# A change to a kernel

A Trainium2 kernel in Tile for eight cores. Each change is traced through the code before it is run; then its result is given, and at the end why.

## The reference

~~~python
import numpy as np
import jax
import jax.numpy as jnp
def _softmax(x, axis=-1):
    return jax.nn.softmax(x, axis=axis)
def _gelu(x):
    return jax.nn.gelu(x, approximate=True)
def _silu(x):
    return jax.nn.silu(x)
def _sigmoid(x):
    return jax.nn.sigmoid(x)
def _layernorm(x, axis=-1, eps=1e-05):
    m = jnp.mean(x, axis=axis, keepdims=True)
    v = jnp.var(x, axis=axis, keepdims=True)
    return (x - m) / jnp.sqrt(v + eps)
def _scatter_add(tgt, idx, src, axis=0):
    return tgt.at[idx].add(src)
def _segment_sum(src, seg, n):
    return jax.ops.segment_sum(src, seg, n)
kernel_name = 'mk_seq_postln_d1_jaxref_r4_46268c'
def setup_float32(seed: int=0):
    np.random.seed(seed)
    _w = jnp.asarray
    def _L0_attn_setup():
        import jax, jax.numpy as jnp
        import numpy as np
        N_HEADS = 16
        def _alibi_causal_mask(T, n_heads, dtype):
            slopes = (1.0 / jnp.power(2.0, jnp.arange(1, n_heads + 1, dtype=dtype)))[:, None, None]
            idx = jnp.arange(T)
            rel = (idx[None, :] - idx[:, None]).astype(dtype)
            alibi = jnp.tril(rel)
            causal = jnp.where(idx[None, :] > idx[:, None], -jnp.inf, 0.0).astype(dtype)
            return (alibi + causal)[None, :, :] * slopes
        key = jax.random.key(0)
        ks = jax.random.split(key, 5)
        B, T, C = (2, 512, 256)
        scale = 0.02
        return {'x': jax.random.normal(ks[0], (B, T, C), dtype=jnp.float32), 'W_attn': jax.random.normal(ks[1], (C, 3 * C), dtype=jnp.float32) * scale, 'b_attn': jax.random.normal(ks[2], (3 * C,), dtype=jnp.float32) * scale, 'W_proj': jax.random.normal(ks[3], (C, C), dtype=jnp.float32) * scale, 'b_proj': jax.random.normal(ks[4], (C,), dtype=jnp.float32) * scale}
    _L0_attn_in = _L0_attn_setup()
    def _L0_ffn_setup():
        import jax, jax.numpy as jnp
        import numpy as np
        D_IN, D_HID = (256, 1024)
        def _ternary(key, shape):
            return jax.random.randint(key, shape, -1, 2).astype(jnp.float32)
        def _tlin(x, w, s):
            return jnp.einsum('bsi,oi->bso', x, w) * s
        key = jax.random.key(0)
        ks = jax.random.split(key, 12)
        inv = lambda fan: 1.0 / np.sqrt(fan).astype(np.float32)
        return {'x': jax.random.normal(ks[0], (4, 512, D_IN), dtype=jnp.float32), 'w1_w': _ternary(ks[1], (D_HID, D_IN)), 'w1_s': jax.random.uniform(ks[2], (D_HID,), dtype=jnp.float32) * inv(D_IN), 'w2_w': _ternary(ks[3], (D_HID, D_IN)), 'w2_s': jax.random.uniform(ks[4], (D_HID,), dtype=jnp.float32) * inv(D_IN), 'h1_w': _ternary(ks[5], (D_HID, D_HID)), 'h1_s': jax.random.uniform(ks[6], (D_HID,), dtype=jnp.float32) * inv(D_HID), 'h2_w': _ternary(ks[7], (D_HID, D_HID)), 'h2_s': jax.random.uniform(ks[8], (D_HID,), dtype=jnp.float32) * inv(D_HID), 'w3_w': _ternary(ks[9], (D_IN, D_HID)), 'w3_s': jax.random.uniform(ks[10], (D_IN,), dtype=jnp.float32) * inv(D_HID)}
    _L0_ffn_in = _L0_ffn_setup()
    _d = {'L0_attn_x': _L0_attn_in['x'], 'L0_attn_W_attn': _L0_attn_in['W_attn'], 'L0_attn_b_attn': _L0_attn_in['b_attn'], 'L0_attn_W_proj': _L0_attn_in['W_proj'], 'L0_attn_b_proj': _L0_attn_in['b_proj'], 'L0_ffn_w1_w': _L0_ffn_in['w1_w'], 'L0_ffn_w1_s': _L0_ffn_in['w1_s'], 'L0_ffn_w2_w': _L0_ffn_in['w2_w'], 'L0_ffn_w2_s': _L0_ffn_in['w2_s'], 'L0_ffn_h1_w': _L0_ffn_in['h1_w'], 'L0_ffn_h1_s': _L0_ffn_in['h1_s'], 'L0_ffn_h2_w': _L0_ffn_in['h2_w'], 'L0_ffn_h2_s': _L0_ffn_in['h2_s'], 'L0_ffn_w3_w': _L0_ffn_in['w3_w'], 'L0_ffn_w3_s': _L0_ffn_in['w3_s']}
    _x0 = _d['L0_attn_x']
    _d['L0_attn_x'] = jax.random.normal(jax.random.fold_in(jax.random.key(0), 1), (1, 4096, 256), dtype=_x0.dtype)
    del _x0
    return _d
def reference_float32(L0_attn_x, L0_attn_W_attn, L0_attn_b_attn, L0_attn_W_proj, L0_attn_b_proj, L0_ffn_w1_w, L0_ffn_w1_s, L0_ffn_w2_w, L0_ffn_w2_s, L0_ffn_h1_w, L0_ffn_h1_s, L0_ffn_h2_w, L0_ffn_h2_s, L0_ffn_w3_w, L0_ffn_w3_s):
    def _L0_attn_ref(x, W_attn, b_attn, W_proj, b_proj):
        import jax, jax.numpy as jnp
        import numpy as np
        N_HEADS = 16
        def _alibi_causal_mask(T, n_heads, dtype):
            slopes = (1.0 / jnp.power(2.0, jnp.arange(1, n_heads + 1, dtype=dtype)))[:, None, None]
            idx = jnp.arange(T)
            rel = (idx[None, :] - idx[:, None]).astype(dtype)
            alibi = jnp.tril(rel)
            causal = jnp.where(idx[None, :] > idx[:, None], -jnp.inf, 0.0).astype(dtype)
            return (alibi + causal)[None, :, :] * slopes
        B, T, C = x.shape
        H = N_HEADS
        D = C // H
        qkv = x @ W_attn + b_attn
        q, k, v = jnp.split(qkv, 3, axis=-1)
        q = q.reshape(B, T, H, D).transpose(0, 2, 1, 3)
        k = k.reshape(B, T, H, D).transpose(0, 2, 1, 3)
        v = v.reshape(B, T, H, D).transpose(0, 2, 1, 3)
        att = jnp.einsum('bhtd,bhsd->bhts', q, k) / jnp.sqrt(jnp.asarray(D, x.dtype))
        att = att + _alibi_causal_mask(T, H, x.dtype)[None]
        att = jax.nn.softmax(att, axis=-1)
        y = jnp.einsum('bhts,bhsd->bhtd', att, v)
        y = y.transpose(0, 2, 1, 3).reshape(B, T, C)
        return y @ W_proj + b_proj
    def _L0_ffn_ref(x, w1_w, w1_s, w2_w, w2_s, h1_w, h1_s, h2_w, h2_s, w3_w, w3_s):
        import jax, jax.numpy as jnp
        import numpy as np
        D_IN, D_HID = (256, 1024)
        def _ternary(key, shape):
            return jax.random.randint(key, shape, -1, 2).astype(jnp.float32)
        def _tlin(x, w, s):
            return jnp.einsum('bsi,oi->bso', x, w) * s
        h = jax.nn.silu(_tlin(x, w1_w, w1_s)) * _tlin(x, w2_w, w2_s)
        h = jax.nn.gelu(_tlin(h, h1_w, h1_s), approximate=False)
        h = jax.nn.gelu(_tlin(h, h2_w, h2_s), approximate=False)
        return _tlin(h, w3_w, w3_s)
    x = L0_attn_x
    x = _layernorm(x + _L0_attn_ref(x, L0_attn_W_attn, L0_attn_b_attn, L0_attn_W_proj, L0_attn_b_proj), axis=-1)
    x = _layernorm(x + _L0_ffn_ref(x, L0_ffn_w1_w, L0_ffn_w1_s, L0_ffn_w2_w, L0_ffn_w2_s, L0_ffn_h1_w, L0_ffn_h1_s, L0_ffn_h2_w, L0_ffn_h2_s, L0_ffn_w3_w, L0_ffn_w3_s), axis=-1)
    return x
_drawn_inputs = setup_float32
def setup_float32(seed=0):
    import zlib
    import numpy as np
    out = dict(_drawn_inputs(seed))
    spreads = {}
    factors = {'L0_attn_W_attn': 3.072,
     'L0_attn_b_attn': 7.598,
     'L0_attn_W_proj': 2.872,
     'L0_attn_b_proj': 2.899,
     'L0_ffn_w1_w': 8.0,
     'L0_ffn_w1_s': 8.0,
     'L0_ffn_w2_w': 8.0,
     'L0_ffn_w2_s': 8.0,
     'L0_ffn_h1_w': 8.0,
     'L0_ffn_h1_s': 8.0,
     'L0_ffn_h2_w': 8.0,
     'L0_ffn_h2_s': 8.0,
     'L0_ffn_w3_w': 8.0,
     'L0_ffn_w3_s': 8.0}
    for name, (base, spread) in spreads.items():
        noise = np.random.default_rng([zlib.crc32(name.encode()), seed]).standard_normal(out[name].shape)
        drawn = base * np.exp(spread * noise) if base else spread * noise
        out[name] = jnp.asarray(drawn.astype(out[name].dtype))
    for name, factor in factors.items():
        out[name] = (out[name] * factor).astype(out[name].dtype)
    return out
def setup_inputs():
    return {k: jnp.asarray(v).astype(jnp.bfloat16) for k, v in setup_float32(0).items()}
def reference(**inputs):
    out = reference_float32(**{k: v.astype(jnp.float32) for k, v in inputs.items()})
    return jax.tree.map(lambda v: v.astype(jnp.bfloat16), out)
~~~

## The kernel

This version passes the check below. Parts that the changes do not touch are left out, as marked.

~~~python
import contextlib
import ml_dtypes
import numpy as np
import concourse.bass as bass
import concourse.tile as tile
from concourse import mybir
BF = mybir.dt.bfloat16
F32 = mybir.dt.float32
ACT = mybir.ActivationFunctionType
ALU = mybir.AluOpType
T, C, H, D, HID = 4096, 256, 16, 16, 1024
NR = 8
# ... lines 13 to 15 left out
def _consts():
# ... lines 17 to 23 left out
    augq = np.zeros((128, 4, 512))
    kc = np.zeros((128, 8, 4))
    qc = np.zeros((NR, 128, 4))
    for g in range(4):
        for s in range(4):
# ... lines 29 to 34 left out
            augq[b : b + 2, g] = 1
            augq[b + 2, g] = -slope * ((i0 >> 4) << 4)
            augq[b + 3, g] = -slope * (i0 & 15)
# ... lines 38 to 48 left out
    bf = dict(ident=np.eye(128), mask=mask, augk=augk, augq=augq, sel=sel)
# ... lines 50 to 52 left out
def _head_banks(c, h):
    w = WIN[h]
    items = []
    for kb in range(8 * c + 8):
        a = max(0, 16 * (kb - 8 * c))
        b = 128 if w is None else min(128, 16 * (kb - 8 * c) + 16 + w // 8)
        if b > a:
            items.append((kb, a, b))
    wide = [x for x in items if x[0] < 8 * c]
    diag = {kb - 8 * c: (kb, a, b) for kb, a, b in items if kb >= 8 * c}
    order = (0, 1, 7, 2, 6, 3, 5, 4) if w is None else range(8)
    banks, cur, n = [], [], 0
    for kb, a, b in wide + [diag[t] for t in order]:
        if n + b - a > 512:
            banks.append((h, cur, n))
            cur, n = [], 0
        cur.append((kb, a, b, n))
        n += b - a
    banks.append((h, cur, n))
    return [(h, segs, n, [o for kb, a, b, o in segs if kb >= 8 * c]) for h, segs, n in banks]
def _runs(offs):
    offs = sorted(offs)
    runs = []
    while offs:
        best = [offs[0]]
        for o in offs[1:]:
            st = o - offs[0]
            r = [offs[0]]
            while r[-1] + st in offs:
                r.append(r[-1] + st)
            if len(r) > len(best):
                best = r
# ... lines 85 to 91 stand in the diff
        for s in range(4):
# ... lines 93 to 99 stand in the diff
        if o + st * ct <= 512:
            v = p[:, bi : bi + nb, o : o + st * ct]
            return v.rearrange("p b (k s) -> p b k s", s=st)[:, :, :, 0:16]
        lo = 512 - st * ct
        v = p[:, bi : bi + nb, lo:512]
        return v.rearrange("p b (k s) -> p b k s", s=st)[:, :, :, o - lo : o - lo + 16]
    x = ins["L0_attn_x"]
    out = outs[0]
    cst = {k: nc.inline_tensor(v, name="cst_" + k) for k, v in _consts().items()}
    with tc.tile_pool(name="per", bufs=1) as per:
        main = contextlib.ExitStack()
# ... lines 111 to 117 stand in the diff
        bcol = per.tile([128, 12], BF, name="bcol")
        bprow = per.tile([1, 256], BF, name="bprow")
        cprow = per.tile([1, 256], BF, name="cprow")
        wa = per.tile([128, 2, 768], BF, name="wa")
# ... lines 122 to 126 left out
        KT = per.tile([128, 4, T], BF, name="KT")
        QT = per.tile([128, 4, 512], BF, name="QT")
        V = per.tile([128, 32, 16, 18], BF, name="V")
        yT = per.tile([128, 4, 512], BF, name="yT")
        z32 = per.tile([128, 4, 256], F32, name="z32")
        zT = per.tile([128, 2, 512], BF, name="zT")
        w1T = per.tile([128, 2, HID], BF, name="w1T")
# ... lines 134 to 139 stand in the diff
        s3b = per.tile([128, 256], BF, name="s3b")
        res_e = per.tile([128, 770], BF, name="res_e")
        res_l = per.tile([128, 256], BF, name="res_l")
        sel = per.tile([128, 4, 128], BF, name="sel")
# ... lines 144 to 152 left out
        def open_pools(stack, p_bufs):
            return [
                stack.enter_context(p)
                for p in (
# ... lines 157 to 164 stand in the diff
        rot, small, ppool, sps, bgps, accps = open_pools(main, 6)
        xTs = {}
        def load_xT(sc):
            xTs[sc] = rot.tile([128, 2, 512], BF, name="xT", tag="xT", bufs=4)
            nc.sync.dma_start_transpose(out=xTs[sc][:], in_=xs[512 * sc : 512 * sc + 512, :])
# ... lines 170 to 173 left out
        def warm(k):
            ps = bgps.tile([128, 512], F32, name="bgw", tag="bg")
            for _ in range(k):
# ... lines 177 to 189 left out
        nc.sync.dma_start_transpose(out=xownT[:], in_=xownr[bass.ds(pid, 1)].rearrange("o q c -> (o q) c"))
# ... lines 191 to 193 left out
        nc.scalar.dma_start(out=augq[:, 0:1], in_=cst["augq"][:, 0:1, :])
        nc.sync.dma_start(out=qct[:], in_=cst["qc"][bass.ds(pid, 1)].rearrange("o p c -> (o p) c"))
        nc.sync.dma_start(out=mask[:], in_=cst["mask"][bass.ds(pid, 1)].rearrange("o p c -> (o p) c"))
        nc.scalar.dma_start(out=wa[:, :, 512:768], in_=wsrc[:, :, 512:768])
        nc.scalar.dma_start(out=augk[:, 1:4], in_=cst["augk"][:, 1:4, :])
        nc.scalar.dma_start(out=augq[:, 1:4], in_=cst["augq"][:, 1:4, :])
# ... lines 200 to 204 left out
        nc.sync.dma_start(out=xown[:], in_=xr[bass.ds(pid, 1)].rearrange("o u b c -> (o u) b c"))
# ... lines 206 to 214 left out
        nc.gpsimd.memset(V[:, 0:8, :, 16:17], 1.0)
        nc.gpsimd.memset(wp[:], 0.0)
        nc.gpsimd.memset(V[:, 8:32, :, 16:17], 1.0)
# ... lines 218 to 221 left out
        for q, nm in enumerate(("w1", "w2", "h1", "h2")):
# ... lines 223 to 226 left out
        for sc in range(4, 8):
            load_xT(sc)
        for nm, dst in (("w1", w1T), ("w2", w2T), ("h1", h1T), ("h2", h2T), ("w3", w3T)):
# ... lines 230 to 232 left out
            for q in range(0, rows, st):
                nc.sync.dma_start_transpose(out=dst[:, :, q : q + st], in_=wsrc[q : q + st, :])
        wkv = wk[:].rearrange("p k h d -> p k (h d)")
        wqv = wq[:].rearrange("p k h d -> p k (h d)")
        def k_evac(sc, g, ps):
            nc.vector.scalar_tensor_tensor(
                out=KT[:, g, 512 * sc : 512 * sc + 512], in0=ps, scalar=kc[:, sc, g : g + 1],
                in1=augk[:, g, :], op0=ALU.add, op1=ALU.add,
            )
        def u_K2(ch, g):
            def f():
                ps = sps.tile([128, 2, 512], F32, name="sc", tag="sc")
                for q in range(2):
                    for k in range(2):
                        nc.tensor.matmul(
                            ps[:, q, :], lhsT=wkv[:, k, 128 * g : 128 * g + 128], rhs=xTs[2 * ch + q][:, k, :],
                            start=(k == 0), stop=(k == 1),
                        )
                for q in range(2):
                    k_evac(2 * ch + q, g, ps[:, q, :])
            return 0.86, f, None
        def u_K(sc, g):
            def f():
                ps = bgps.tile([128, 512], F32, name="bg", tag="bg")
                for k in range(2):
                    nc.tensor.matmul(
                        ps[:], lhsT=wkv[:, k, 128 * g : 128 * g + 128], rhs=xTs[sc][:, k, :], start=(k == 0), stop=(k == 1)
                    )
                k_evac(sc, g, ps[:])
            return 0.45, f, None
        def u_V(sc):
            def f():
                ps = sps.tile([128, 4, 256], F32, name="scv", tag="sc")
                for b in range(4):
                    for k in range(2):
                        nc.tensor.matmul(
                            ps[:, b, :], lhsT=xTs[sc][:, k, 128 * b : 128 * b + 128], rhs=wa[:, k, 512:768],
                            start=(k == 0), stop=(k == 1),
# ... lines 271 to 277 stand in the diff
                    for k in range(2):
                        nc.tensor.matmul(
                            ps[:, b, :], lhsT=xTs[sc][:, k, 256 * hf + 128 * b : 256 * hf + 128 * b + 128],
# ... lines 281 to 287 stand in the diff
                ps = bgps.tile([128, 512], F32, name="bg", tag="bg")
                for k in range(2):
                    nc.tensor.matmul(
                        ps[:], lhsT=wqv[:, k, 128 * g : 128 * g + 128], rhs=xownT[:, k, :], start=(k == 0), stop=(k == 1)
                    )
                nc.vector.scalar_tensor_tensor(
                    out=QT[:, g, :], in0=ps[:], scalar=qc[:, g : g + 1], in1=augq[:, g, :], op0=ALU.add, op1=ALU.add
                )
            return 0.45, f, None
        def u_norm(col, src, n):
            box = []
            def f():
                sq = rot.tile([128, 4, 512], BF, name="sq", tag="sq", bufs=1)
                for gp in range(2):
                    v = src[:, 2 * gp : 2 * gp + 2, :]
                    nc.vector.tensor_tensor(out=sq[:, 2 * gp : 2 * gp + 2, :], in0=v, in1=v, op=ALU.mult)
                box.append(sq)
            def f2():
                ps = bgps.tile([128, 512], F32, name="bg", tag="bg")
                for g in range(4):
                    nc.tensor.matmul(ps[:], lhsT=sel[:, g, :], rhs=box[0][:, g, :], start=(g == 0), stop=(g == 3))
                nc.vector.tensor_reduce(out=nmx[:, col : col + 1], in_=ps[:], axis=mybir.AxisListType.X, op=ALU.max)
            return [(0.21, f, None), (1.05, f2, None)]
# ... lines 311 to 316 left out
        def u_consts():
            ps = bgps.tile([128, 256], F32, name="psk", tag="bg")
# ... lines 319 to 338 left out
        def u_proj(c):
            def f():
                ps = bgps.tile([128, 256], F32, name="psk", tag="bg")
                for g in range(4):
                    nc.tensor.matmul(
                        ps[:], lhsT=yT[:, g, 128 * c : 128 * c + 128], rhs=wp[:, g, :], start=(g == 0), stop=(g == 3)
                    )
                r = rot.tile([128, 256], F32, name="r1", tag="r1")
                nc.vector.tensor_tensor(out=r[:], in0=ps[:], in1=xown[:, c, :], op=ALU.add)
                mv, rstd = layernorm_stats(r[:])
                nc.vector.tensor_scalar(
                    out=z32[:, c, :], in0=r[:], scalar1=mv[:, 0:1], scalar2=rstd[:, 0:1], op0=ALU.subtract, op1=ALU.mult
                )
                zb = rot.tile([128, 256], BF, name="zb", tag="zb")
                nc.vector.tensor_copy(zb[:], z32[:, c, :])
                zbs[c] = zb
            return 0.45, f, None
        zbs = {}
        def u_zT(c):
            def f():
                ps = bgps.tile([128, 2, 128], BF, name="psx", tag="bg")
                for k in range(2):
                    nc.tensor.transpose(ps[:, k, :], zbs[c][:, 128 * k : 128 * k + 128], ident[:])
                nc.vector.tensor_copy(zT[:, :, 128 * c : 128 * c + 128], ps[:])
            return 0.2, f, None
        def ffn_units(t0, n, tailmode):
            hb = rot.tile([128, 8, 256], BF, name="hb", tag="fb", bufs=3)
            g1 = rot.tile([128, 8, 256], BF, name="g1", tag="fb", bufs=3)
            g2 = rot.tile([128, 8, 256], BF, name="g2", tag="fb", bufs=3)
            pre = rot.tile([128, 8, 256], F32, name="pre", tag="wn_h", bufs=1)
            per_bank = 512 // n
            gates = [[10**6] for _ in range(4)]
            units = []
            def do(dt, f):
                if tailmode:
                    f()
                else:
                    later.append((step[0] + dt, f))
            def fps():
                return sps.tile([128, 512], F32, name="psk", tag="sc")
            def group(w, src, kn, o0, evac, gate):
                box = []
                us = []
                allm = [(o, k) for o in range(per_bank) for k in range(kn)]
                for i in range(0, len(allm), 8):
                    def f(i=i):
                        if i == 0:
                            box.append(bgps.tile([128, per_bank, n], F32, name="psk", tag="bg"))
# ... lines 387 to 393 left out
                    us.append((len(allm[i : i + 8]) * n / 1950.0, f, gate if i == 0 else None) + ((1,) if i else ()))
                return us
# ... lines 396 to 399 left out
            def ua1(o0):
                def evac(ps):
                    th = rot.tile([128, 512], F32, name="th", tag="th")
# ... lines 403 to 405 left out
                    def fin():
                        nc.vector.scalar_tensor_tensor(out=pr, in0=tv, scalar=1.0, in1=pr, op0=ALU.add, op1=ALU.mult)
                        nc.gpsimd.tensor_tensor(out=pr, in0=pr, in1=bc(wsf[:, 0, :], o0), op=ALU.mult)
                        if o0 + per_bank == 8:
                            gates[0][0] = step[0] + 1
                    do(1, lambda: nc.scalar.activation(tv, pr, ACT.Tanh))
                    do(2, fin)
                return group(w1T, lambda k: zT[:, k, t0 : t0 + n], 2, o0, evac, None)
            def ua2(o0):
                def evac(ps):
                    nc.vector.tensor_tensor(out=sl(hb, o0), in0=ps, in1=sl(pre, o0), op=ALU.mult)
                    if o0 + per_bank == 8:
                        gates[1][0] = step[0] + 1
                return group(w2T, lambda k: zT[:, k, t0 : t0 + n], 2, o0, evac, gates[0])
            def ub(li, w, src, dst, o0):
                def evac(ps):
                    nc.vector.tensor_tensor(out=sl(pre, o0), in0=ps, in1=bc(wsf[:, li, :], o0), op=ALU.mult)
                    if o0 + per_bank == 8:
                        do(1, lambda: gelu(li, dst))
                return group(w, lambda k: src[:, k, :n], 8, o0, evac, gates[li])
            def gelu(li, dst):
                nc.scalar.activation(dst[:, :, :n], pre[:, :, :n], ACT.Gelu)
                gates[li + 1][0] = step[0] + 2
            def ua_tail(o):
                def f():
                    ps = sps.tile([128, 2, 512], F32, name="sc", tag="sc")
                    for q, w in ((0, w1T), (1, w2T)):
                        for k in range(2):
                            nc.tensor.matmul(
                                ps[:, q, 0:n], lhsT=w[:, k, 128 * o : 128 * o + 128], rhs=zT[:, k, t0 : t0 + n],
                                start=(k == 0), stop=(k == 1),
                            )
                    th = rot.tile([128, 512], F32, name="th", tag="th")
# ... lines 439 to 448 left out
            def ub_tail(li, w, src, dst, o):
                def f():
                    ps = fps()
                    for k in range(8):
                        nc.tensor.matmul(
                            ps[:, 0:n], lhsT=w[:, k, 128 * o : 128 * o + 128], rhs=src[:, k, :n], start=(k == 0), stop=(k == 7)
                        )
                    nc.scalar.activation(dst[:, o, :n], ps[:, 0:n], ACT.Gelu, scale=wsf[:, li, o : o + 1])
                return 0.45, f, None
            def uc(c):
                def f():
                    ps = bgps.tile([128, 256], F32, name="psk", tag="bg")
                    lo = 128 * c - t0
                    for k in range(8):
                        nc.tensor.matmul(ps[:], lhsT=g2[:, k, lo : lo + 128], rhs=w3T[:, k, :], start=(k == 0), stop=(k == 7))
                    r = rot.tile([128, 256], F32, name="r1", tag="r1")
# ... lines 465 to 473 left out
            if tailmode:
                units += [ua_tail(o) for o in range(8)]
                units += [ub_tail(1, h1T, hb, g1, o) for o in range(8)]
                units += [ub_tail(2, h2T, g1, g2, o) for o in range(8)]
            else:
# ... lines 479 to 482 left out
                for li, w, src, dst in ((1, h1T, hb, g1), (2, h2T, g1, g2)):
                    for o in range(0, 8, per_bank):
                        units += ub(li, w, src, dst, o)
            units += [uc(c) for c in range(t0 // 128, (t0 + n) // 128)]
            return units
        def kv_units(ch):
            us = []
            for sc in (2 * ch, 2 * ch + 1):
# ... lines 491 to 509 stand in the diff
            for k in range(max(map(len, mms))):
                for m in mms:
                    if k < len(m):
                        s, c, g, ps, bi, (kb, a, b, off) = m[k]
                        nc.tensor.matmul(
                            ps[:, bi, off : off + b - a], lhsT=KT[s : s + 32, g, 128 * kb : 128 * kb + 128],
                            rhs=QT[s : s + 32, g, 128 * c + a : 128 * c + b], start=True, stop=True,
                            tile_position=(s, 0), skip_group_check=True,
                        )
# ... lines 519 to 527 stand in the diff
                nc.scalar.activation(p[:, :, 0:n0], ps[:, :, 0:n0], ACT.Exp)
            elif n0 == 512 and n1:
                pf, sf = p[:].rearrange("p b n -> p (b n)"), ps[:].rearrange("p b n -> p (b n)")
                nc.scalar.activation(pf[:, 0 : n0 + n1], sf[:, 0 : n0 + n1], ACT.Exp)
            else:
                nc.scalar.activation(p[:, 0, 0:n0], ps[:, 0, 0:n0], ACT.Exp)
                if n1:
                    nc.scalar.activation(p[:, 1, 0:n1], ps[:, 1, 0:n1], ACT.Exp)
            same = len(banks) > 1 and banks[0][3] == banks[1][3]
            for bi in (0,) if same else range(len(banks)):
                nb = 2 if same else 1
                for o, st, ct in _runs(banks[bi][3]):
                    m = mask[:].unsqueeze(1).unsqueeze(1).to_broadcast([128, nb, ct, 16])
                    pv_ = p[:, bi : bi + nb, o : o + 16] if ct == 1 else None
                    if ct == 1:
                        pv_ = p[:, bi : bi + nb, o : o + 16].unsqueeze(2)
                    else:
# ... lines 545 to 580 stand in the diff
            den = rot.tile([128, 128], F32, name="den", tag="den")
            nc.vector.stream_shuffle(den[:], ysb[:], [16] * 32)
            rec = rot.tile([128, 128], F32, name="rec", tag="rec")
# ... lines 584 to 594 stand in the diff
        bg = []
        kvq = []
# ... lines 597 to 636 stand in the diff
                    e[1]()
            def finish_group():
                while bg and len(bg[0]) > 3:
                    bg.pop(0)[1]()
            def pop_bg(budget):
                if bg and len(bg[0]) > 3:
                    cst_, f = bg.pop(0)[:2]
                    f()
                    return budget - cst_
                while urgent and urgent[0][0] <= step[0]:
                    budget -= urgent[0][1]
                    urgent.pop(0)[2]()
                    return budget
                q = kvq if kvq else bg
                if q and budget > 0.2 and (q[0][2] is None or q[0][2][0] <= step[0]):
                    cst_, f = q.pop(0)[:2]
                    f()
                    budget -= cst_
                return budget
            def flush():
                while bg or later:
                    run_later()
# ... lines 659 to 709 stand in the diff
                cc.remote_dma_broadcast_einops(
                    early_all[:], res_e[:], remote_sem=cc.sems[0], repeat="R p f -> S p R f"
                )
                for u in ffn_units(384, 128, True):
                    u[1]()
                cc.remote_dma_broadcast_einops(
                    late_all[:], res_l[:], remote_sem=cc.sems[1], repeat="R p f -> S p R f"
                )
                cc.wait_inc(cc.sems[0], 16, acquire=[early_all[:]])
                cc.wait_inc(cc.sems[1], 16, acquire=[late_all[:]])
            for b in range(3):
                nc.sync.dma_start(out=ov[:, b], in_=early_all[:, :, 256 * b : 256 * b + 256])
            nc.sync.dma_start(out=ov[:, 3], in_=late_all[:])
            cnt = bgps.tile([128, 8], F32, name="cnt", tag="bg")
            nc.tensor.matmul(cnt[0:1, :], lhsT=onec[:], rhs=early_all[:, :, 768], start=True, stop=True)
# ... lines 725 to 727 left out
        main.close()
        def guarded():
            nonlocal rot, small, ppool, sps, bgps, accps
            with contextlib.ExitStack() as stack:
# ... lines 732 to 738 stand in the diff
                bpb = ppool.tile([128, 256], BF, name="bpb")
                wpn = ppool.tile([128, 2, 256], BF, name="wpn")
                Y = ppool.tile([128, 256], F32, name="Y")
                nc.sync.dma_start(out=qp[:], in_=cst["rowidx"][:, :])
# ... lines 743 to 753 left out
                def transposed(dst, src):
                    ps = bgps.tile([128, 2, 128], BF, name="psx", tag="bg")
                    for k in range(2):
                        nc.tensor.transpose(ps[:, k, :], src[:, 128 * k : 128 * k + 128], ident[:])
                    nc.vector.tensor_copy(dst, ps[:])
                orows = out.rearrange("o t c -> (o t) c")
                with tc.For_i(0, 32, 1) as qb:
                    rows = bass.ds(qb * 128, 128)
                    xq = rot.tile([128, 256], BF, name="xq", tag="xq")
                    nc.sync.dma_start(out=xq[:], in_=xs[rows, :])
                    xqT = rot.tile([128, 2, 128], BF, name="xqT", tag="xqT")
                    transposed(xqT[:], xq)
                    ps = sps.tile([128, 4, 128], F32, name="sq4", tag="sc")
# ... lines 767 to 772 left out
                    qT = rot.tile([128, 4, 128], BF, name="qT", tag="qT")
# ... lines 774 to 776 left out
                    nc.sync.dma_start(out=S[:], in_=cst["keyidx"][:, :].to_broadcast([128, 4096]))
                    nc.vector.tensor_scalar(
                        out=M[:], in0=S[:], scalar1=qp[:, 0:1], scalar2=-1e30, op0=ALU.is_gt, op1=ALU.mult
                    )
                    nc.vector.tensor_scalar(out=qp[:], in0=qp[:], scalar1=128.0, scalar2=None, op0=ALU.add)
                    for h in range(16):
                        g, b = h // 4, 32 * (h % 4)
                        for j in range(4):
                            ps = sps.tile([128, 2, 512], F32, name="sc", tag="sc")
                            for q in range(2):
                                nc.tensor.matmul(
                                    ps[:, q, :], lhsT=qT[b : b + 32, g, :],
                                    rhs=KT[b : b + 32, g, 1024 * j + 512 * q : 1024 * j + 512 * q + 512],
                                    start=True, stop=True, tile_position=(b, 0),
                                )
                            cols = slice(1024 * j, 1024 * j + 1024)
                            nc.vector.tensor_tensor(
                                out=S[:, cols], in0=ps[:].rearrange("p b n -> p (b n)"), in1=M[:, cols], op=ALU.add
                            )
# ... lines 796 to 802 stand in the diff
                            pT = rot.tile([128, 8, 128], BF, name="pT", tag="pT")
                            for k in range(8):
                                kb = 8 * k8 + k
                                nc.tensor.transpose(tp[:, k, :], P[:, 128 * kb : 128 * kb + 128], ident[:])
                            nc.vector.tensor_copy(pT[:], tp[:])
                            for k in range(8):
                                kb = 8 * k8 + k
                                nc.tensor.matmul(
                                    ya[:, 0:17], lhsT=pT[:, k, :], rhs=V[:, kb, h, 0:17], start=(kb == 0), stop=(kb == 31)
# ... lines 812 to 817 left out
                    yb = rot.tile([128, 256], BF, name="yb", tag="yb")
                    nc.vector.tensor_tensor(out=yb[:], in0=Y[:], in1=bv[:], op=ALU.add)
                    ybT = rot.tile([128, 2, 128], BF, name="ybT", tag="xqT")
                    transposed(ybT[:], yb)
                    ps = bgps.tile([128, 256], F32, name="psk", tag="bg")
                    for k in range(2):
                        nc.tensor.matmul(ps[:], lhsT=ybT[:, k, :], rhs=wpn[:, k, :], start=(k == 0), stop=(k == 1))
                    r = rot.tile([128, 256], F32, name="r1", tag="r1")
# ... lines 826 to 832 left out
                    zb = rot.tile([128, 256], BF, name="zb", tag="zb")
                    nc.vector.tensor_copy(zb[:], z32[:, 0, :])
                    transposed(zT[:, :, 0:128], zb)
                    for u in ffn_units(0, 128, True):
# ... lines 837 to 841 left out
~~~

## The check

Each version is built for the chip and then run in the instruction-level simulator with its race detector on. The run must end, and the outputs must be finite and agree with the reference within bounds. A version can fail by a data race, a semaphore race, a deadlock, NaN or inf, wrong values, a read of memory that it has not written, or a refusal by the build. The simulator fills memory that was never written with NaN and refuses most reads of bytes that still belong to an earlier tile. Tile gives a tile its slot at its first write; tiles of one tag take their slots in the order in which the code first writes them, while other ready work may be reordered; a deadlock over slots is found when the kernel is built.

## Change 1, to the kernel above

~~~diff
--- before.py
+++ after.py
@@ -85,7 +85,7 @@
         runs.append((best[0], best[1] - best[0] if len(best) > 1 else 16, len(best)))
         offs = [o for o in offs if o not in best]
     return runs
-def _tiles(c, g):
+def _steps(c, g):
     per = [_head_banks(c, 4 * g + s) for s in range(4)]
     order = []
     for k in range(max(map(len, per))):
@@ -93,7 +93,11 @@
             if k < len(per[s]):
                 order.append(per[s][k])
     order.sort(key=lambda b: -b[2])
-    return [order[i : i + 2] for i in range(0, len(order), 2)]
+    steps = []
+    while order:
+        steps.append([t for t in (order[0:2], order[2:4], order[4:5]) if t])
+        order = order[5:]
+    return steps
 def kernel(tc: tile.TileContext, ins: dict, outs: list) -> None:
     nc = tc.nc
     def bass_strided(p, bi, nb, o, st, ct):
@@ -111,7 +115,6 @@
         ident = per.tile([128, 128], BF, name="ident")
         mask = per.tile([128, 16], BF, name="mask")
         augk = per.tile([128, 4, 512], BF, name="augk")
-        augq = per.tile([128, 4, 512], BF, name="augq")
         qct = per.tile([128, 4], F32, name="qct")
         kc = per.tile([128, 8, 4], F32, name="kc")
         qc = per.tile([128, 4], F32, name="qc")
@@ -134,6 +137,8 @@
         w2T = per.tile([128, 2, HID], BF, name="w2T")
         h1T = per.tile([128, 8, HID], BF, name="h1T")
         h2T = per.tile([128, 8, HID], BF, name="h2T")
+        early_all = per.tile([128, 8, 770], BF, name="early_all")
+        augq = early_all[:].rearrange("p r c -> p (r c)")[:, 0:2048].rearrange("p (g n) -> p g n", g=4)
         w3T = per.tile([128, 8, C], BF, name="w3T")
         ws = per.tile([128, 4, 8], BF, name="ws")
         wsf = per.tile([128, 3, 8], F32, name="wsf")
@@ -157,8 +162,8 @@
                     tc.tile_pool(name="rot", bufs=2),
                     tc.tile_pool(name="small", bufs=4),
                     tc.tile_pool(name="pp", bufs=p_bufs),
-                    tc.tile_pool(name="sps", bufs=3, space=bass.MemoryType.PSUM),
-                    tc.tile_pool(name="bgps", bufs=1, space=bass.MemoryType.PSUM),
+                    tc.tile_pool(name="sps", bufs=2, space=bass.MemoryType.PSUM),
+                    tc.tile_pool(name="bgps", bufs=2, space=bass.MemoryType.PSUM),
                     tc.tile_pool(name="accps", bufs=1, space=bass.MemoryType.PSUM),
                 )
             ]
@@ -271,7 +276,7 @@
                         )
                 nc.scalar.copy(out=V[:, 4 * sc : 4 * sc + 4, :, 0:16], in_=ps[:].rearrange("p b (h d) -> p b h d", d=16))
             return 0.86, f, None
-        def u_V1(sc, hf):
+        def u_V1(sc, hf, on_act=False):
             def f():
                 ps = bgps.tile([128, 2, 256], F32, name="bgv", tag="bg")
                 for b in range(2):
@@ -281,7 +286,11 @@
                             rhs=wa[:, k, 512:768], start=(k == 0), stop=(k == 1),
                         )
                 kb = 4 * sc + 2 * hf
-                nc.vector.tensor_copy(V[:, kb : kb + 2, :, 0:16], ps[:].rearrange("p b (h d) -> p b h d", d=16))
+                dst, sv = V[:, kb : kb + 2, :, 0:16], ps[:].rearrange("p b (h d) -> p b h d", d=16)
+                if on_act:
+                    nc.scalar.copy(out=dst, in_=sv)
+                else:
+                    nc.vector.tensor_copy(dst, sv)
             return 0.45, f, None
         def u_Q(g):
             def f():
@@ -491,19 +500,24 @@
                 us += [u_V1(sc, 0), u_V1(sc, 1)] + [u_K(sc, g) for g in range(4)]
             return us
         seq = []
+        steps = []
         for c in range(4):
             for g in range(4):
-                ts = _tiles(c, g)
-                for i, t in enumerate(ts):
-                    seq.append((c, g, t, i == 0, i == len(ts) - 1))
+                ss = _steps(c, g)
+                for i, ts in enumerate(ss):
+                    steps.append((c, g, list(range(len(seq), len(seq) + len(ts))), i == len(ss) - 1))
+                    seq += [(c, g, t) for t in ts]
         pt = {}
         spend = {}
         accs = {}
         def qk(*idx):
             mms = []
             for i in idx:
-                c, g, banks, _, _ = seq[i]
-                ps = sps.tile([128, 2, 512], F32, name="sc", tag="sc")
+                c, g, banks = seq[i]
+                if len(banks) == 2:
+                    ps = sps.tile([128, 2, 512], F32, name="sc", tag="sc")
+                else:
+                    ps = sps.tile([128, 1, 512], F32, name="s1", tag="s1", bufs=1)
                 spend[i] = ps
                 for bi, (h, segs, n, _) in enumerate(banks):
                     mms.append([(32 * (h % 4), c, g, ps, bi, seg) for seg in segs])
@@ -519,9 +533,12 @@
             for i in idx:
                 ex(i)
         def ex(i):
-            c, g, banks, _, _ = seq[i]
+            c, g, banks = seq[i]
             ps = spend.pop(i)
-            p = ppool.tile([128, 2, 512], BF, name="p", tag="p")
+            if len(banks) == 2:
+                p = ppool.tile([128, 2, 512], BF, name="p", tag="p")
+            else:
+                p = ppool.tile([128, 1, 512], BF, name="p1", tag="p1", bufs=3)
             n0 = banks[0][2]
             n1 = banks[1][2] if len(banks) > 1 else 0
             if n0 == n1:
@@ -545,36 +562,27 @@
                         pv_ = bass_strided(p, bi, nb, o, st, ct)
                     nc.gpsimd.tensor_tensor(out=pv_, in0=pv_, in1=m, op=ALU.mult)
             pt[i] = p
-        def pv(idx, fill):
-            groups = []
+        def pv(k, fill):
+            c, g, idx, last = steps[k]
+            mms = []
             for i in idx:
-                c, g, banks, first, last = seq[i]
                 p = pt.pop(i)
-                strips = {b[0] % 4 for b in banks}
-                mms = [[(h, c, g, p, bi, seg) for seg in segs] for bi, (h, segs, n, _) in enumerate(banks)]
-                if groups and (groups[-1][0] == g or not (groups[-1][1] & strips)):
-                    groups[-1][2].extend(mms)
-                else:
-                    groups.append([g, strips, mms])
-            order = []
-            for _, _, mms in groups:
-                order += [m[k] for k in range(max(map(len, mms))) for m in mms if k < len(m)]
-            for h, c, g, p, bi, (kb, a, b, off) in order:
+                mms += [[(h, p, bi, seg) for seg in segs] for bi, (h, segs, n, _) in enumerate(seq[i][2])]
+            order = [m[j] for j in range(max(map(len, mms))) for m in mms if j < len(m)]
+            for h, p, bi, (kb, a, b, off) in order:
                 s = 32 * (h % 4)
                 nc.tensor.matmul(
                     acc[s : s + 17, a:b], lhsT=V[:, kb, h, 0:17], rhs=p[:, bi, off : off + b - a],
                     start=(c, h) not in started, stop=True, tile_position=(0, s), skip_group_check=True,
                 )
                 started.add((c, h))
-            if not seq[idx[-1]][4]:
+            if last:
+                norm(c, g)
+            else:
                 for _ in range(fill):
                     nc.tensor.matmul(
                         acc[:], lhsT=zt[:, 0:128], rhs=zt[:, 0:128], start=False, stop=True, skip_group_check=True
                     )
-            for i in idx:
-                c, g, banks, first, last = seq[i]
-                if last:
-                    norm(c, g)
         def norm(c, g):
             ysb = rot.tile([128, 128], F32, name="ysb", tag="ysb")
             nc.vector.tensor_copy(ysb[:], acc[:])
@@ -584,11 +592,11 @@
             nc.vector.reciprocal(rec[:], den[:])
             nc.vector.tensor_tensor(out=yT[:, g, 128 * c : 128 * c + 128], in0=ysb[:], in1=rec[:], op=ALU.mult)
             if g == 3:
-                urgent.append([step[0] + 3, 0.45, u_proj(c)[1]])
-                urgent.append([step[0] + 6, 0.2, u_zT(c)[1]])
+                urgent.append([step[0] + 2, 0.45, u_proj(c)[1]])
+                urgent.append([step[0] + 4, 0.2, u_zT(c)[1]])
                 urgent.sort(key=lambda u: u[0])
                 if c in (1, 2):
-                    later.append((step[0] + 7, lambda: bg.extend(ffn_units(*((0, 256) if c == 1 else (256, 128)), False))))
+                    later.append((step[0] + 5, lambda: start_ffn(*((0, 256) if c == 1 else (256, 128)))))
         step = [0]
         urgent = []
         started = set()
@@ -597,40 +605,38 @@
         later = []
         engines = {mybir.EngineType.PE, mybir.EngineType.Activation, mybir.EngineType.DVE, mybir.EngineType.Pool}
         with tc.manual_schedule(engines=engines):
-            n = len(seq)
+            n = len(steps)
+            future = [11.3 + 23.1 + 11.6]
             def start_chunk(c):
-                if c == 0:
-                    for g in range(4):
-                        kvq.append(u_K2(1, g))
-                    kvq.extend([u_V(2), u_V(3)])
-                elif c < 3:
+                if c < 3:
                     kvq.extend(kv_units(c + 1))
                 if c == 1:
                     urgent.append([step[0] + 2, 0.3, u_consts])
+                    for col, src in [(8, QT[:])] + [(sc, KT[:, :, 512 * sc : 512 * sc + 512]) for sc in range(4)]:
+                        bg.extend(u_norm(col, src, 512))
+                    future[0] -= 5 * 1.26
                 if c == 2:
                     later.append((step[0] + 2, u_w3))
-                if c == 1:
-                    bg.extend(u_norm(8, QT[:], 512))
-                    for sc in range(4):
-                        bg.extend(u_norm(sc, KT[:, :, 512 * sc : 512 * sc + 512], 512))
                 if c == 3:
                     for sc in range(4, 8):
                         bg.extend(u_norm(sc, KT[:, :, 512 * sc : 512 * sc + 512], 512))
                     bg.append((0.0, u_verdict, None))
+                    future[0] -= 4 * 1.26
+            def start_ffn(t0, nt):
+                us = ffn_units(t0, nt, False)
+                future[0] -= sum(u[0] for u in us)
+                bg.extend(us)
             warm(10)
-            u_K2(0, 0)[1]()
-            u_Q(0)[1]()
-            qk(0)
-            u_K2(0, 1)[1]()
-            u_V(0)[1]()
-            qk(1)
-            u_V(1)[1]()
-            qk(2)
-            u_Q(1)[1]()
-            early = {2: [u_K2(0, 2), u_Q(2)], 3: [u_K2(0, 3), u_Q(3)]}
+            for u in (u_K(0, 0), u_K(1, 0), u_Q(0)):
+                u[1]()
+            early = {
+                0: [u_V1(0, 0, True), u_V1(0, 1, True), u_K(0, 1), u_K(1, 1), u_Q(1)],
+                1: [u_V1(1, 0, True), u_V1(1, 1), u_K(0, 2), u_K(1, 2), u_Q(2)],
+                3: [u_K(0, 3), u_K(1, 3), u_Q(3)],
+            }
             cur_chunk = 0
             start_chunk(0)
-            LAG = 4
+            LAG = 2
             def run_later():
                 for e in [e for e in later if e[0] <= step[0]]:
                     later.remove(e)
@@ -659,51 +665,40 @@
                     while bg and (bg[0][2] is None or bg[0][2][0] <= step[0]):
                         bg.pop(0)[1]()
                     step[0] += 1
-            def next_qk(q):
-                nonlocal cur_chunk
-                qs = [i for i in (q, q + 1) if 3 <= i < n]
-                for i in qs:
-                    if seq[i][0] != cur_chunk:
+            used = 0.0
+            for k in range(n + LAG):
+                step[0] += 1
+                run_later()
+                if k < n:
+                    c, g, idx, _ = steps[k]
+                    if c != cur_chunk:
                         finish_group()
                         while kvq:
                             kvq.pop(0)[1]()
-                        cur_chunk = seq[i][0]
-                        start_chunk(cur_chunk)
-                    if seq[i][0] == 0 and i + 2 < n:
-                        for u in early.pop(seq[i + 2][1], ()):
-                            u[1]()
-                if qs:
-                    qk(*qs)
-            pvn = 0
-            for j in range(0, n + 2 * LAG, 2):
-                step[0] += 1
-                left = len([i for i in range(j + 2, n) if seq[i][0] == cur_chunk])
-                steps = max(1, (left + 1) // 2)
-                leftall = max(1, (n - j) // 2 + 1)
-                budget = max(sum(u[0] for u in kvq) / steps, min(1.1, sum(u[0] for u in kvq + bg) / leftall * 1.3))
-                if not kvq:
-                    budget = max(budget, 0.6)
-                run_later()
-                next_qk(j + 1)
-                b0 = budget
+                        cur_chunk = c
+                        start_chunk(c)
+                    left = sum(1 for q in range(k, n) if steps[q][0] == c)
+                    budget = max(sum(u[0] for u in kvq) / left, (sum(u[0] for u in kvq + bg) + future[0]) / max(3, n - k - 2))
+                    budget = b0 = max(0.6, min(budget, 2.4))
+                    qk(*idx[:2])
+                    for u in early.pop(k, ()):
+                        u[1]()
+                else:
+                    budget = b0 = 1.0
+                budget = pop_bg(budget)
+                if b0 > 1.5:
+                    budget = pop_bg(budget)
+                if k >= LAG:
+                    pv(k - LAG, max(0, int((0.6 - used) / 0.066 + 0.9)))
+                budget = pop_bg(budget)
+                if k < n and idx[2:]:
+                    qk(*idx[2:])
                 budget = pop_bg(budget)
                 used = b0 - budget
-                idx = []
-                while pvn < n and pvn <= j - LAG + 3 and len(idx) < 3:
-                    idx.append(pvn)
-                    pvn += 1
-                    if seq[pvn - 1][4]:
-                        break
-                if budget > 0.6:
-                    budget = pop_bg(budget)
-                if idx:
-                    pv(idx, 4 if used > 0.3 and bg and budget > 0.2 else max(0, 8 - int(used / 0.06)))
-                budget = pop_bg(budget)
             finish_group()
             for u in urgent:
                 u[2]()
             flush()
-            early_all = rot.tile([128, 8, 770], BF, name="early_all", tag="e1", bufs=1)
             late_all = rot.tile([128, 8, 256], BF, name="late_all", tag="e2", bufs=1)
             ov = out.rearrange("o (b u r) c -> u (o b) r c", b=4, u=128, r=8)
             with tc.collective(replica_groups=[list(range(8))], shared_outs=[early_all[:], late_all[:]], sems=2) as cc:
@@ -732,7 +727,7 @@
                 rot, small, ppool, sps, bgps, accps = open_pools(stack, 1)
                 S = ppool.tile([128, 4096], F32, name="S")
                 M = ppool.tile([128, 4096], BF, name="M")
-                P = ppool.tile([128, 4096], BF, name="P")
+                P = early_all[:].rearrange("p r c -> p (r c)")[:, 0:4096]
                 qp = ppool.tile([128, 1], F32, name="qp")
                 qcg = ppool.tile([128, 4], F32, name="qcg")
                 bv = ppool.tile([128, 256], BF, name="bv")
@@ -796,7 +791,7 @@
                         mx = small.tile([128, 1], F32, name="mx")
                         nc.vector.tensor_reduce(out=mx[:], in_=S[:], axis=mybir.AxisListType.X, op=ALU.max)
                         nc.vector.tensor_scalar(out=mx[:], in0=mx[:], scalar1=-1.0, scalar2=None, op0=ALU.mult)
-                        nc.scalar.activation(P[:], S[:], ACT.Exp, bias=mx[:, 0:1])
+                        nc.scalar.activation(P, S[:], ACT.Exp, bias=mx[:, 0:1])
                         ya = accps.tile([128, 32], F32, name="ya", tag="ya")
                         for k8 in range(4):
                             tp = sps.tile([128, 8, 128], BF, name="tp", tag="sc")
~~~

### Trace

1. Diff in order.
- `_tiles` becomes `_steps`: up to five banks per step, as tiles of 2, 2 and 1.
- `augq` is now a view of the first 2048 columns of `early_all`, which moves from `rot` to `per`.
- `sps` goes from 3 to 2 bufs, `bgps` from 1 to 2.
- `u_V1` may evacuate on ScalarE.
- `seq` entries lose their flags; `steps` is added.
- `qk`/`ex` gain one-bank tags `s1` (bufs 1) and `p1` (bufs 3).
- `pv` takes one step; fill runs only when the step is not last.
- Urgent and later offsets shrink to 2, 4 and 5; `start_ffn` and `future` are added.
- The prologue uses `u_K` and `u_V1`; LAG becomes 2.
- The main loop is rewritten.
- The guarded `P` becomes a view of `early_all`.

2. PSUM banks. Main: `sc` is [128,2,512] F32, 4 KiB, 2 banks times 2 = 4; `s1` is 1; `bg` is 2; the accumulator is 1. The sum is 8, and before it was 6+1+1 = 8. The Trainium skill's PSUM page gives 8 banks of 2 KiB, so it fits exactly. Guarded opens no `s1`: 4+2+1 = 7.

3. SBUF. Main: `early_all` is 8·770·2 = 12320 bytes in either pool; `augq` frees 4096; `p1` adds 3·1024 = 3072. Net is 1024 less. Guarded: +12320 −4096 −8192 (`P`) = +32 bytes. The growth is negligible.

4. Bank steps by hand. For c=0 a head with `w is None` has widths 128+112+16+96+32+80+48 = 512, then 64: two banks. Four such heads give 8 banks: step one holds tiles 2, 2, 1 and step two holds 2, 1. For c=3 there are 3072 wide columns (6 banks) plus 2, so 32 banks and 7 steps. Every tile has one or two banks, at most one single per step. In `ex`, a single has n1 = 0, so it goes to `p[:, 0, 0:n0]`; `same` is false and the mask uses `nb = 1`. Indices fit [128,1,512].

5. Can p slots lock? In step k, `qk(*idx[:2])` precedes `pv(k - LAG)`. Live then are steps k-2, k-1 and k: at most 6 `p`, matching `open_pools(main, 6)`. Singles: 3 `p1`, bufs 3. Step k-3 was consumed by the `pv` of step k-1. `sc`: two tiles of step k wait for the exps of step k-1, emitted earlier. `s1` waits for an earlier exp likewise. Every wait points backwards.

6. Who writes K, Q and V before they are read? Step 0 reads group 0: K(0,0), K(1,0), Q(0) come first. `early[0]` writes group 1 before k=1. `early[1]` writes group 2; group 1 needs at least one step, so group 2 starts at k>=2. `early[3]` writes group 3 after the first `qk` of k=3. Does group 3 start by k=3? Groups 0 and 1 take at least one step each; group 2 has two when its heads are unwindowed. `WIN` is left out, but heads 8 to 11 have slopes of at most 1/512, a decay of at most 8 over 4096 keys, which hardly permits a window. Group 3 then starts at k>=4. V blocks 0 to 7 are written in `early[0]` and `early[1]`, before the first `pv` at k=2. For later chunks `while kvq:` drains before the chunk's first `qk`.

7. Accumulation. `start=(c, h) not in started` clears one quadrant's bits; head h owns quadrant `s`, and its two banks within a step run in PE order. A fill adds zero to, or writes zero over, a strip; a strip not yet started is cleared by its own start. Rows s+17 to s+31 are read by `ysb`: with five banks in c=0, group 0, the first step is last and has no fill. The old loop also reached this first `norm` without fill, so that initialisation belongs to unprinted lines the change leaves alone. Bank conflict in QK: one bank holds one head, hence one row tile.

8. Urgent order. Chunk 1 begins at step k0: `u_consts` is due k0+2; `norm(0,3)` runs at k0+1, so `u_proj(0)` is due k0+3 and the sort keeps consts first. `u_zT(1)` is due at S+4, `start_ffn` at S+5. Could an FFN matmul precede zT? `pop_bg` serves due urgents before any non-continuation background unit, and the first FFN unit is no continuation. Columns 0:256 are written first. The leftovers for c=3 run before `flush()`.

9. Could `th` (bufs 2) lock? The budget may now allow three `ua1` units of 0.525 in one step t, for example 1.3 → 0.775 → 0.25. At t+1 ScalarE then gets tanh A, B, C; C needs A's slot, released by `fin` A on VectorE at t+2. Does VectorE depend, before that `fin`, on ScalarE work behind tanh C? At t+1 the PE's `qk(k)` needs exps of step k-1, already ahead of C; `pv(k-2)` needs older p tiles; unit D's evacuation and any `norm` need only the PE. VectorE reaches `fin` A and C proceeds: a stall and no cycle.

10. `bg` with two slots: continuations still go first, and `finish_group()` precedes the kvq drain, so at most one tile stays open. `u_norm` for chunk 1 reads KT of 0 to 3 and all QT, complete by then.

11. The alias. `augq` is written by two ScalarE-queue DMAs and last read by `u_Q(3)` at k=3. Peers write `early_all` by `remote_dma_broadcast_einops`. Could a peer write while `u_Q` still reads? The bytes are one tile, named in `shared_outs`, so the collective depends on that tile's earlier accesses before readiness is signalled. Each peer also sends only after its own `res_e`, at the end. Guarded `P` is written by ScalarE after `wait_inc(cc.sems[0], 16, ...)` and after the output DMAs and `cnt` matmul, all tracked on the same tile. Unprinted guarded lines might read `augq`; printed ones use `qcg`.

12. Operands. `nc.scalar.copy` from PSUM to a strided bf16 V is a legal ScalarE read and SBUF write. `P` and `augq` are access patterns, sliced and no longer called as tiles.

13. Weighing: no step ended in a fault. The riskiest new access is the remote write over `augq`'s bytes, closed by `shared_outs=[early_all[:], ...]` on the tile `u_Q` reads; next is the exact fit of 6 `p` and 3 `p1`. The forecast is a pass, with residual doubt about left-out lines and slot order.

Verdict before the run: it passes the check (chance of passing: 77 in 100).

### Result

The version passed the check.

## Why change 1 passed

A near version produced NaN or inf:

~~~text
concourse.bass_interp.WorkerFailure: Worker process crashed during simulation: 1 (exit code 1), 2 (exit code 1), 3 (exit code 1), 4 (exit code 1), 5 (exit code 1), 6 (exit code 1), 7 (exit code 1), 8 (exit code 1)
Worker 1 raised bass_rust.NonfiniteError: dt.float32@sc_251_set:[[1024, 128], [512, 2], [1, 480]]_acted has 33623 nonfinite elements, 27.362467447916668%
(The other workers' errors are in this exception's `raised`, and on stderr.)
~~~

From that version to this one:

~~~diff
--- before.py
+++ after.py
@@ -138,5 +138,6 @@
         h1T = per.tile([128, 8, HID], BF, name="h1T")
         h2T = per.tile([128, 8, HID], BF, name="h2T")
-        augq = h2T[:, 0:4, 0:512]
+        early_all = per.tile([128, 8, 770], BF, name="early_all")
+        augq = early_all[:].rearrange("p r c -> p (r c)")[:, 0:2048].rearrange("p (g n) -> p g n", g=4)
         w3T = per.tile([128, 8, C], BF, name="w3T")
         ws = per.tile([128, 4, 8], BF, name="ws")
@@ -699,5 +700,4 @@
                 u[2]()
             flush()
-            early_all = rot.tile([128, 8, 770], BF, name="early_all", tag="e1", bufs=1)
             late_all = rot.tile([128, 8, 256], BF, name="late_all", tag="e2", bufs=1)
             ov = out.rearrange("o (b u r) c -> u (o b) r c", b=4, u=128, r=8)
@@ -728,5 +728,5 @@
                 S = ppool.tile([128, 4096], F32, name="S")
                 M = ppool.tile([128, 4096], BF, name="M")
-                P = ppool.tile([128, 4096], BF, name="P")
+                P = early_all[:].rearrange("p r c -> p (r c)")[:, 0:4096]
                 qp = ppool.tile([128, 1], F32, name="qp")
                 qcg = ppool.tile([128, 4], F32, name="qcg")
@@ -792,5 +792,5 @@
                         nc.vector.tensor_reduce(out=mx[:], in_=S[:], axis=mybir.AxisListType.X, op=ALU.max)
                         nc.vector.tensor_scalar(out=mx[:], in0=mx[:], scalar1=-1.0, scalar2=None, op0=ALU.mult)
-                        nc.scalar.activation(P[:], S[:], ACT.Exp, bias=mx[:, 0:1])
+                        nc.scalar.activation(P, S[:], ACT.Exp, bias=mx[:, 0:1])
                         ya = accps.tile([128, 32], F32, name="ya", tag="ya")
                         for k8 in range(4):
~~~

The riskiest edit moves `augq` into bytes that belong to another tile. `augq` needs a host that nothing else writes between its two DMAs and the last `u_Q`.

The near version used `h2T[:, 0:4, 0:512]`. In program order the DMAs into `augq` come first. Then the weight loop runs `nc.sync.dma_start_transpose(out=dst[:, :, q : q + st], ...)` with `dst` equal to `h2T`. `u_Q`, with `in1=augq[:, g, :]`, is traced only afterwards. Tile orders accesses as the code writes them, so `u_Q` added `h2` weights, ternary values times 8, in place of the constants.

`ex` applies `ACT.Exp` to the scores with no bias, so wrong terms in `QT` can overflow. The message names a two-bank `sc` tile of 480 columns, `_acted`, with nonfinite elements. That fits the Exp where `n0 == n1`; overflow there is the likely reading, since the message prints no operands.

Here the host is `early_all`. In the printed code its other writers are the broadcast, after `flush()`, and the guarded `P`, later still. `shared_outs=[early_all[:], late_all[:]]` ties the peers' writes to this tile. Reads of `early_all` after `cc.wait_inc(cc.sems[0], 16, acquire=[early_all[:]])` wait for the count, and so does the write through `P`.

On a chip. No chip run of this version is shown, and a pass in the simulator leaves that open.

The trace in hindsight. The forecast was right. Step 11 decided it: it names the DMAs, the last reader `u_Q(3)`, the remote write and `P`, all on one tile. It does not test whether another load falls between the DMAs and `u_Q`, which is what broke the near version; for `early_all` no printed line does. Step 6 rested on the left-out `WIN` for its claim that group 3 starts at k>=4, and step 7 on unprinted initialisation of the accumulator rows. The pass settles both for these inputs in the simulator. It does not show that the guarded path, where `P` is used, was taken.

To carry over. When a constant is moved into another tile's bytes, list every writer of the host tile in program order, weight loads included, and check that none stands between the constant's load and its last read.
